# Warm-up matmuls before the table look-ups, a separate PSUM bank pair for the first unit with later selects, and GpSimd products in the one-hot ring's memory

A Trainium2 kernel in raw Bass, reviewed for correctness before it was run.

## The reference

~~~python
import numpy as np
import jax
import jax.numpy as jnp
def _softmax(x, axis=-1):
    return jax.nn.softmax(x, axis=axis)
def _gelu(x):
    return jax.nn.gelu(x, approximate=True)
def _silu(x):
    return jax.nn.silu(x)
def _sigmoid(x):
    return jax.nn.sigmoid(x)
def _layernorm(x, axis=-1, eps=1e-05):
    m = jnp.mean(x, axis=axis, keepdims=True)
    v = jnp.var(x, axis=axis, keepdims=True)
    return (x - m) / jnp.sqrt(v + eps)
def _scatter_add(tgt, idx, src, axis=0):
    return tgt.at[idx].add(src)
def _segment_sum(src, seg, n):
    return jax.ops.segment_sum(src, seg, n)
kernel_name = 'mk_dlrm_tower_d1_rec_r8_8823ed'
def setup_inputs(seed: int=0):
    np.random.seed(seed)
    _w = jnp.asarray
    def _rec_inputs():
        import jax
        import jax.numpy as jnp
        _tk = jax.random.key(seed)
        dense_ctx = jax.random.normal(jax.random.fold_in(_tk, 190), (2048, 16), jnp.float32)
        ids = jnp.stack([jax.random.randint(jax.random.fold_in(_tk, 200 + f), (2048,), 0, v, jnp.int32) for f, v in enumerate([12500, 1000, 1250, 1000, 1000, 12500, 1250, 125000, 125000, 12500, 12500, 1000, 1250, 125000, 1250, 125000, 1250, 125000, 1000, 1250, 1250, 1250, 1250, 1000, 1000, 1250, 12500, 125000, 12500, 125000, 125000, 125000])], axis=1)
        tbl_0 = 0.05 * jax.random.normal(jax.random.fold_in(_tk, 500 + 0), (12500, 16), jnp.float32)
        tbl_1 = 0.05 * jax.random.normal(jax.random.fold_in(_tk, 500 + 1), (1000, 16), jnp.float32)
        tbl_2 = 0.05 * jax.random.normal(jax.random.fold_in(_tk, 500 + 2), (1250, 16), jnp.float32)
        tbl_3 = 0.05 * jax.random.normal(jax.random.fold_in(_tk, 500 + 3), (1000, 16), jnp.float32)
        tbl_4 = 0.05 * jax.random.normal(jax.random.fold_in(_tk, 500 + 4), (1000, 16), jnp.float32)
        tbl_5 = 0.05 * jax.random.normal(jax.random.fold_in(_tk, 500 + 5), (12500, 16), jnp.float32)
        tbl_6 = 0.05 * jax.random.normal(jax.random.fold_in(_tk, 500 + 6), (1250, 16), jnp.float32)
        tbl_7 = 0.05 * jax.random.normal(jax.random.fold_in(_tk, 500 + 7), (125000, 16), jnp.float32)
        tbl_8 = 0.05 * jax.random.normal(jax.random.fold_in(_tk, 500 + 8), (125000, 16), jnp.float32)
        tbl_9 = 0.05 * jax.random.normal(jax.random.fold_in(_tk, 500 + 9), (12500, 16), jnp.float32)
        tbl_10 = 0.05 * jax.random.normal(jax.random.fold_in(_tk, 500 + 10), (12500, 16), jnp.float32)
        tbl_11 = 0.05 * jax.random.normal(jax.random.fold_in(_tk, 500 + 11), (1000, 16), jnp.float32)
        tbl_12 = 0.05 * jax.random.normal(jax.random.fold_in(_tk, 500 + 12), (1250, 16), jnp.float32)
        tbl_13 = 0.05 * jax.random.normal(jax.random.fold_in(_tk, 500 + 13), (125000, 16), jnp.float32)
        tbl_14 = 0.05 * jax.random.normal(jax.random.fold_in(_tk, 500 + 14), (1250, 16), jnp.float32)
        tbl_15 = 0.05 * jax.random.normal(jax.random.fold_in(_tk, 500 + 15), (125000, 16), jnp.float32)
        tbl_16 = 0.05 * jax.random.normal(jax.random.fold_in(_tk, 500 + 16), (1250, 16), jnp.float32)
        tbl_17 = 0.05 * jax.random.normal(jax.random.fold_in(_tk, 500 + 17), (125000, 16), jnp.float32)
        tbl_18 = 0.05 * jax.random.normal(jax.random.fold_in(_tk, 500 + 18), (1000, 16), jnp.float32)
        tbl_19 = 0.05 * jax.random.normal(jax.random.fold_in(_tk, 500 + 19), (1250, 16), jnp.float32)
        tbl_20 = 0.05 * jax.random.normal(jax.random.fold_in(_tk, 500 + 20), (1250, 16), jnp.float32)
        tbl_21 = 0.05 * jax.random.normal(jax.random.fold_in(_tk, 500 + 21), (1250, 16), jnp.float32)
        tbl_22 = 0.05 * jax.random.normal(jax.random.fold_in(_tk, 500 + 22), (1250, 16), jnp.float32)
        tbl_23 = 0.05 * jax.random.normal(jax.random.fold_in(_tk, 500 + 23), (1000, 16), jnp.float32)
        tbl_24 = 0.05 * jax.random.normal(jax.random.fold_in(_tk, 500 + 24), (1000, 16), jnp.float32)
        tbl_25 = 0.05 * jax.random.normal(jax.random.fold_in(_tk, 500 + 25), (1250, 16), jnp.float32)
        tbl_26 = 0.05 * jax.random.normal(jax.random.fold_in(_tk, 500 + 26), (12500, 16), jnp.float32)
        tbl_27 = 0.05 * jax.random.normal(jax.random.fold_in(_tk, 500 + 27), (125000, 16), jnp.float32)
        tbl_28 = 0.05 * jax.random.normal(jax.random.fold_in(_tk, 500 + 28), (12500, 16), jnp.float32)
        tbl_29 = 0.05 * jax.random.normal(jax.random.fold_in(_tk, 500 + 29), (125000, 16), jnp.float32)
        tbl_30 = 0.05 * jax.random.normal(jax.random.fold_in(_tk, 500 + 30), (125000, 16), jnp.float32)
        tbl_31 = 0.05 * jax.random.normal(jax.random.fold_in(_tk, 500 + 31), (125000, 16), jnp.float32)
        _rk = jax.random.fold_in(_tk, 7)
        W_top1 = 0.0441942 * jax.random.normal(jax.random.fold_in(_tk, 801), (512, 512), jnp.float32)
        W_top2 = 0.0441942 * jax.random.normal(jax.random.fold_in(_tk, 802), (512, 256), jnp.float32)
        W_top3 = 0.0625 * jax.random.normal(jax.random.fold_in(_tk, 803), (256, 1), jnp.float32)
        b_top1 = jnp.zeros((512,), jnp.float32)
        b_top2 = jnp.zeros((256,), jnp.float32)
        return (dense_ctx, ids, tbl_0, tbl_1, tbl_2, tbl_3, tbl_4, tbl_5, tbl_6, tbl_7, tbl_8, tbl_9, tbl_10, tbl_11, tbl_12, tbl_13, tbl_14, tbl_15, tbl_16, tbl_17, tbl_18, tbl_19, tbl_20, tbl_21, tbl_22, tbl_23, tbl_24, tbl_25, tbl_26, tbl_27, tbl_28, tbl_29, tbl_30, tbl_31, W_top1, b_top1, W_top2, b_top2, W_top3)
    dense_ctx, ids, tbl_0, tbl_1, tbl_2, tbl_3, tbl_4, tbl_5, tbl_6, tbl_7, tbl_8, tbl_9, tbl_10, tbl_11, tbl_12, tbl_13, tbl_14, tbl_15, tbl_16, tbl_17, tbl_18, tbl_19, tbl_20, tbl_21, tbl_22, tbl_23, tbl_24, tbl_25, tbl_26, tbl_27, tbl_28, tbl_29, tbl_30, tbl_31, W_top1, b_top1, W_top2, b_top2, W_top3 = _rec_inputs()
    def _L0_rec_setup():
        import jax, jax.numpy as jnp
        import numpy as np
        def _pair_indices(num_fields: int):
            row, col = ([], [])
            for i in range(num_fields - 1):
                for j in range(i + 1, num_fields):
                    row.append(i)
                    col.append(j)
            return (np.asarray(row, dtype=np.int32), np.asarray(col, dtype=np.int32))
        key = jax.random.key(seed)
        B, F, D = (2048, 32, 16)
        x = jax.random.normal(key, (B, F, D), dtype=jnp.float32)
        return {'x': x}
    _L0_rec_all = _L0_rec_setup()
    _L0_rec_in = {k: v for k, v in _L0_rec_all.items() if k in ()}
    del _L0_rec_all
    return {'dense_ctx': dense_ctx, 'ids': ids, 'tbl_0': tbl_0, 'tbl_1': tbl_1, 'tbl_2': tbl_2, 'tbl_3': tbl_3, 'tbl_4': tbl_4, 'tbl_5': tbl_5, 'tbl_6': tbl_6, 'tbl_7': tbl_7, 'tbl_8': tbl_8, 'tbl_9': tbl_9, 'tbl_10': tbl_10, 'tbl_11': tbl_11, 'tbl_12': tbl_12, 'tbl_13': tbl_13, 'tbl_14': tbl_14, 'tbl_15': tbl_15, 'tbl_16': tbl_16, 'tbl_17': tbl_17, 'tbl_18': tbl_18, 'tbl_19': tbl_19, 'tbl_20': tbl_20, 'tbl_21': tbl_21, 'tbl_22': tbl_22, 'tbl_23': tbl_23, 'tbl_24': tbl_24, 'tbl_25': tbl_25, 'tbl_26': tbl_26, 'tbl_27': tbl_27, 'tbl_28': tbl_28, 'tbl_29': tbl_29, 'tbl_30': tbl_30, 'tbl_31': tbl_31, 'W_top1': W_top1, 'b_top1': b_top1, 'W_top2': W_top2, 'b_top2': b_top2, 'W_top3': W_top3}
def reference(dense_ctx, ids, tbl_0, tbl_1, tbl_2, tbl_3, tbl_4, tbl_5, tbl_6, tbl_7, tbl_8, tbl_9, tbl_10, tbl_11, tbl_12, tbl_13, tbl_14, tbl_15, tbl_16, tbl_17, tbl_18, tbl_19, tbl_20, tbl_21, tbl_22, tbl_23, tbl_24, tbl_25, tbl_26, tbl_27, tbl_28, tbl_29, tbl_30, tbl_31, W_top1, b_top1, W_top2, b_top2, W_top3):
    import jax
    import jax.numpy as jnp
    def _L0_rec_ref(x):
        import jax, jax.numpy as jnp
        import numpy as np
        def _pair_indices(num_fields: int):
            row, col = ([], [])
            for i in range(num_fields - 1):
                for j in range(i + 1, num_fields):
                    row.append(i)
                    col.append(j)
            return (np.asarray(row, dtype=np.int32), np.asarray(col, dtype=np.int32))
        num_fields = x.shape[1]
        row, col = _pair_indices(num_fields)
        return jnp.sum(x[:, row, :] * x[:, col, :], axis=2)
    e = jnp.stack([tbl_0[ids[:, 0]], tbl_1[ids[:, 1]], tbl_2[ids[:, 2]], tbl_3[ids[:, 3]], tbl_4[ids[:, 4]], tbl_5[ids[:, 5]], tbl_6[ids[:, 6]], tbl_7[ids[:, 7]], tbl_8[ids[:, 8]], tbl_9[ids[:, 9]], tbl_10[ids[:, 10]], tbl_11[ids[:, 11]], tbl_12[ids[:, 12]], tbl_13[ids[:, 13]], tbl_14[ids[:, 14]], tbl_15[ids[:, 15]], tbl_16[ids[:, 16]], tbl_17[ids[:, 17]], tbl_18[ids[:, 18]], tbl_19[ids[:, 19]], tbl_20[ids[:, 20]], tbl_21[ids[:, 21]], tbl_22[ids[:, 22]], tbl_23[ids[:, 23]], tbl_24[ids[:, 24]], tbl_25[ids[:, 25]], tbl_26[ids[:, 26]], tbl_27[ids[:, 27]], tbl_28[ids[:, 28]], tbl_29[ids[:, 29]], tbl_30[ids[:, 30]], tbl_31[ids[:, 31]]], axis=1)
    z = _L0_rec_ref(e)
    z = z.reshape(z.shape[0], -1)
    h = jnp.concatenate([z, dense_ctx], axis=1)
    h = jnp.maximum(h @ W_top1 + b_top1, 0.0)
    h = jnp.maximum(h @ W_top2 + b_top2, 0.0)
    y = h @ W_top3
    return y
_drawn_inputs = setup_inputs
def setup_inputs(seed=0):
    import zlib
    import numpy as np
    out = dict(_drawn_inputs(seed))
    spreads = {'b_top1': (0.0, 0.1), 'b_top2': (0.0, 0.1)}
    factors = {'tbl_0': 5.13,
     'tbl_1': 4.794,
     'tbl_2': 4.543,
     'tbl_3': 4.594,
     'tbl_4': 3.864,
     'tbl_5': 4.949,
     'tbl_6': 4.526,
     'tbl_7': 4.033,
     'tbl_8': 4.548,
     'tbl_9': 4.489,
     'tbl_10': 4.592,
     'tbl_11': 4.315,
     'tbl_12': 4.014,
     'tbl_13': 4.257,
     'tbl_14': 4.562,
     'tbl_15': 4.513,
     'tbl_16': 4.159,
     'tbl_17': 4.793,
     'tbl_18': 4.109,
     'tbl_19': 4.501,
     'tbl_20': 4.148,
     'tbl_21': 4.351,
     'tbl_22': 4.544,
     'tbl_23': 4.689,
     'tbl_24': 4.824,
     'tbl_25': 4.17,
     'tbl_26': 4.571,
     'tbl_27': 4.422,
     'tbl_28': 4.644,
     'tbl_29': 4.452,
     'tbl_30': 4.512,
     'tbl_31': 5.047}
    for name, (base, spread) in spreads.items():
        noise = np.random.default_rng([zlib.crc32(name.encode()), seed]).standard_normal(out[name].shape)
        drawn = base * np.exp(spread * noise) if base else spread * noise
        out[name] = jnp.asarray(drawn.astype(out[name].dtype))
    for name, factor in factors.items():
        out[name] = (out[name] * factor).astype(out[name].dtype)
    return out
~~~

## The kernel before

This version passed the check below.

~~~python
from contextlib import ExitStack
import concourse.bass as bass
from concourse import mybir
P = 128
B, F, D = 2048, 32, 16
N_DENSE, H1, H2 = 16, 512, 256
N_PAIRS = F * (F - 1) // 2
TILES = B // P
HALF_TILES = TILES // 2
WRAP = F // 2
CHUNK = P // F
CHUNKS = (N_PAIRS + N_DENSE) // P
LAST = N_PAIRS - (CHUNKS - 1) * P
F32 = mybir.dt.float32
BF16 = mybir.dt.bfloat16
F16 = mybir.dt.float16
I32 = mybir.dt.int32
ALU = mybir.AluOpType
ACT = mybir.ActivationFunctionType
AX = mybir.AxisListType
VOCABS = [12500, 1000, 1250, 1000, 1000, 12500, 1250, 125000, 125000, 12500, 12500, 1000, 1250, 125000, 1250, 125000,
          1250, 125000, 1000, 1250, 1250, 1250, 1250, 1000, 1000, 1250, 12500, 125000, 12500, 125000, 125000, 125000]
SMALL = [f for f in range(F) if VOCABS[f] == 1250] + [f for f in range(F) if VOCABS[f] == 1000]
LARGE = [f for f in range(F) if f not in SMALL]
FIELDS = SMALL + LARGE
BUNDLES = [[WRAP]] + [list(range(i, i + 4)) for i in range(0, WRAP, 4)]
ALONE, FOUR = 0, 1
KIND = [FOUR if len(b) > 1 else ALONE for b in BUNDLES]
CANDS = [P // (len(b) * D) for b in BUNDLES]
WIDTH = [c * D for c in CANDS]
ROWS = 125
SLICES = [max(VOCABS[SMALL[i]] for i in b) // (c * ROWS) for b, c in zip(BUNDLES, CANDS)]
SHORT = [i for b, c, n in zip(BUNDLES, CANDS, SLICES) for i in b if VOCABS[SMALL[i]] < c * n * ROWS]
SHORT_BLOCK = 96
PARTS = 3
MOST = max(n * w for n, w in zip(SLICES, WIDTH))
HB = B // 2
UNITS = 2 * len(BUNDLES)
RING = 5
ID_PLACES = 3
IDS_PER_P = WRAP * B // P
SUM_COLS = 4 * D
def mlp_input_rows():
    rows = []
    for k in range(1, F // 2 + 1):
        for i in range(F if k < F // 2 else F // 2):
            a, b = sorted((FIELDS[i], FIELDS[(i + k) % F]))
            rows.append(a * (2 * F - a - 1) // 2 + b - a - 1)
    return rows + list(range(N_PAIRS, N_PAIRS + N_DENSE))
def dlrm_tower(nc, dense, ids, small_ids, ids_dram, tables, w1, b1, w2, b2, w3, out):
    with ExitStack() as ctx:
        def sb(name, shape, dt=F32):
            return ctx.enter_context(nc.sbuf_tensor(name, shape, dt))
        def sem(name):
            return ctx.enter_context(nc.semaphore(name))
        emb = sb("emb", [P, TILES, (F + WRAP) * D])
        idx = sb("idx", [P, TILES, F], I32)
        tab = sb("tab", [ROWS, len(SMALL), MOST])
        parts = sb("parts", [ROWS, 2, 4, PARTS, MOST], BF16)
        group_of_int = sb("group_of_int", [ROWS, len(BUNDLES), max(SLICES)], I32)
        group_of = sb("group_of", [ROWS, len(BUNDLES), max(SLICES)])
        cand_int = sb("cand_int", [P, 3], I32)
        cand_of = sb("cand_of", [P, 2])
        ids_flat = [sb("id_alone", [P, B // P], I32), sb("ids_of_four", [P, IDS_PER_P], I32)]
        ids_int = [sb("int_alone", [P, 2, B // P], I32), sb("ints_of_four", [P, 2, IDS_PER_P], I32)]
        ids_f16 = [sb("f16_alone", [P, 2, B // P], F16), sb("f16_of_four", [P, 2, IDS_PER_P], F16)]
        group_ids = sb("group_ids", [P, ID_PLACES, 4, HB], F16)
        cand_ids = sb("cand_ids", [P, 2, B], F16)
        onehot = sb("onehot", [ROWS, RING, 4, HB], BF16)
        sum_cands = sb("sum_cands", [P, 2, SUM_COLS])
        prod = sb("prod", [P, CHUNKS, P * D])
        picked = prod[:, 0, :]
        z_last = sb("z_last", [P, 2, P])
        zT = sb("zT", [P, 2, CHUNKS, P])
        h1T = sb("h1T", [P, H1 // P, P])
        h2T = sb("h2T", [P, H2 // P, P])
        y = sb("y", [1, B])
        w1_sb = sb("w1_sb", [P, CHUNKS, H1])
        w2_sb = sb("w2_sb", [P, H1 // P, H2])
        w3_sb = sb("w3_sb", [P, H2 // P])
        b1_sb = sb("b1_sb", [P, H1 // P])
        b2_sb = sb("b2_sb", [P, H2 // P])
        ident = sb("ident", [P, P])
        bank = ctx.enter_context(nc.psum_tensor("bank", [P, 8, 512], F32))
        Z_BANK, H1_BANK, H2_BANK, Y_BANK = 0, 2, 4, 6
        LOOK_BANK, SMALL_BANK = 2, 6
        ids_loaded = sem("ids_loaded")
        w_loaded = sem("w_loaded")
        dense_loaded = [sem(f"dense_loaded{i}") for i in range(2)]
        ident_zeroed = sem("ident_zeroed")
        ident_ready = sem("ident_ready")
        iotas_made = sem("iotas_made")
        cand_steps = sem("cand_steps")
        sum_cands_made = sem("sum_cands_made")
        tab_zeroed = sem("tab_zeroed")
        tab_loaded = [sem(f"tab_loaded{i}") for i in range(3)]
        ids_loaded_flat = [sem(f"ids_flat_loaded{i}") for i in range(2)]
        ids_split = sem("ids_split")
        ids_converted = sem("ids_converted")
        ids_stored = [sem(f"ids_stored{i}") for i in range(2)]
        groups_loaded = [sem(f"groups_loaded{i}") for i in range(ID_PLACES)]
        cands_loaded = [sem(f"cands_loaded{i}") for i in range(2)]
        first_part = sem("first_part")
        second_part = sem("second_part")
        rests = sem("rests")
        onehot_made = sem("onehot_made")
        looked = sem("looked")
        selected = sem("selected")
        summed = sem("summed")
        small_copied = sem("small_copied")
        gathered = [sem(f"gathered{i}") for i in range(2)]
        prod_ready = sem("prod_ready")
        turned = sem("turned")
        last_prod = sem("last_prod")
        first_last = sem("first_last")
        first_turned = sem("first_turned")
        z_last_ready = sem("z_last_ready")
        dense_placed = sem("dense_placed")
        z_copied = sem("z_copied")
        h1_ready = sem("h1_ready")
        h1_done = sem("h1_done")
        h2_ready = sem("h2_ready")
        h2_done = sem("h2_done")
        y_ready = sem("y_ready")
        y_copied = sem("y_copied")
        stored = sem("stored")
        dense_v = dense.rearrange("(t p) m -> p t m", p=P)
        def slices_before(u):
            return sum(SLICES[v // 2] for v in range(u))
        def tile_turned(t):
            return (CHUNKS - 1) * (t + 2)
        block = ctx.enter_context(nc.Block())
        def part_of(q, k):
            return parts[:, q % 2, 0:len(BUNDLES[q]), k, 0:SLICES[q] * WIDTH[q]]
        def load_tables(eng, q, loaded):
            for i in BUNDLES[q]:
                x = SLICES[q] * CANDS[q]
                rows = VOCABS[SMALL[i]] // x
                eng.dma_start(tab[0:rows, i, 0:x * D], tables[SMALL[i]].rearrange("(p x) d -> p (x d)", x=x)
                              ).then_inc(loaded, 16)
        @block.sync
        def _(sp):
            flat_ids = small_ids.rearrange("f b -> (f b)")
            for kind, part in ((ALONE, flat_ids[WRAP * B:]), (FOUR, flat_ids[0:WRAP * B])):
                sp.dma_start(ids_flat[kind][:], part.rearrange("(p n) -> p n", p=P)).then_inc(ids_loaded_flat[kind], 16)
            load_tables(sp, 1, tab_loaded[1])
            def store_ids(kind):
                for k in range(2):
                    fields = ids_dram[k, WRAP:WRAP + 1, :] if kind == ALONE else ids_dram[k, 0:WRAP, :]
                    sp.dma_start(fields.rearrange("f b -> (f b)").rearrange("(p n) -> p n", p=P),
                                 ids_f16[kind][:, k, :]).then_inc(ids_stored[kind], 16)
            def load_groups(u):
                b = BUNDLES[u // 2]
                h = u % 2
                sp.dma_start(group_ids[:, u % ID_PLACES, 0:len(b), :],
                             ids_dram[0:1, b[0]:b[-1] + 1, h * HB:(h + 1) * HB].to_broadcast([P, len(b), HB])
                             ).then_inc(groups_loaded[u % ID_PLACES], 16)
            def load_cands(q):
                for k, i in enumerate(BUNDLES[q]):
                    sp.dma_start(cand_ids[k * WIDTH[q]:(k + 1) * WIDTH[q], q % 2, :],
                                 ids_dram[1, i:i + 1, :].to_broadcast([WIDTH[q], B])
                                 ).then_inc(cands_loaded[q % 2], 16)
            sp.wait_ge(ids_converted, 1)
            store_ids(ALONE)
            sp.wait_ge(ids_converted, 2)
            store_ids(FOUR)
            sp.wait_ge(ids_stored[ALONE], 32)
            load_groups(0)
            load_groups(1)
            sp.wait_ge(ids_stored[FOUR], 32)
            load_groups(2)
            load_cands(0)
            sp.wait_ge(tab_zeroed, 1)
            load_tables(sp, 2, tab_loaded[2])
            sp.wait_ge(onehot_made, slices_before(1))
            load_groups(3)
            load_cands(1)
            for q in range(3, len(BUNDLES)):
                load_tables(sp, q, tab_loaded[2])
            sp.dma_start(w1_sb[:], w1.rearrange("(c p) n -> p c n", p=P)).then_inc(w_loaded, 16)
            for t in range(2):
                sp.dma_start(z_last[:, t, LAST:P], dense_v[:, t, :]).then_inc(dense_loaded[t], 16)
            sp.dma_start(w2_sb[:], w2.rearrange("(c p) n -> p c n", p=P)).then_inc(w_loaded, 16)
            sp.dma_start(w3_sb[:], w3).then_inc(w_loaded, 16)
            sp.dma_start(b1_sb[:], b1).then_inc(w_loaded, 16)
            sp.dma_start(b2_sb[:], b2).then_inc(w_loaded, 16)
            for u in range(4, UNITS):
                sp.wait_ge(onehot_made, slices_before(u - ID_PLACES + 1))
                load_groups(u)
                if u % 2 == 0:
                    sp.wait_ge(selected, u - 2)
                    load_cands(u // 2)
            with sp.Fori(1, TILES // 2) as j:
                for s in range(2):
                    sp.wait_ge(turned, tile_turned(2 * j + s - 2))
                    sp.dma_start(z_last[:, s, LAST:P], dense_v[:, bass.ds(2 * j + s, 1), :]
                                 ).then_inc(dense_loaded[s], 16)
            sp.wait_ge(y_copied, TILES)
            sp.dma_start(out.rearrange("b o -> o b"), y[:]).then_inc(stored, 16)
            sp.wait_ge(stored, 16)
        @block.gpsimd
        def _(pool):
            nc.gpsimd.memset(ident[:], 0.0).then_inc(ident_zeroed, 1)
            pool.wait_ge(ident_zeroed, 1)
            nc.gpsimd.affine_select(out=ident[:], in_=ident[:], compare_op=ALU.not_equal, fill=1.0, base=0,
                                    pattern=[[-1, P]], channel_multiplier=1).then_inc(ident_ready, 1)
            for q, n in enumerate(SLICES):
                nc.gpsimd.iota(group_of_int[:, q, :], pattern=[[1, max(SLICES)]], base=0, channel_multiplier=n
                               ).then_inc(iotas_made, 1)
            nc.gpsimd.iota(cand_int[:, 0:1], pattern=[[1, 1]], base=0, channel_multiplier=1).then_inc(iotas_made, 1)
            pool.wait_ge(ids_loaded, 16)
            def gather(t):
                s = t % 2
                if t >= 2:
                    pool.wait_ge(gathered[s], t // 2 * 16 * len(LARGE))
                for pos, f in enumerate(LARGE, len(SMALL)):
                    nc.gpsimd.indirect_dma_start(
                        emb[:, t, pos * D:(pos + 1) * D], None, tables[f],
                        bass.IndirectOffsetOnAxis(ap=idx[:, t, f:f + 1], axis=0)).then_inc(gathered[s], 16)
            for t in range(TILES):
                gather(t)
        @block.vector
        def _(dve):
            nc.vector.memset(y[:, 1:2], 0.0).then_inc(turned, CHUNKS - 1)
            nc.vector.memset(y[:, 2:3], 0.0).then_inc(z_copied, 2)
            nc.vector.memset(y[:, 3:4], 0.0).then_inc(h1_done, 2)
            nc.vector.memset(tab[SHORT_BLOCK:ROWS, SHORT[0]:SHORT[-1] + 1, :], 0.0).then_inc(tab_zeroed, 1)
            dve.wait_ge(iotas_made, len(BUNDLES) + 1)
            nc.vector.tensor_copy(group_of[:], group_of_int[:]).then_inc(cand_steps, 1)
            for kind in (ALONE, FOUR):
                nc.vector.tensor_scalar(cand_int[:, kind + 1:kind + 2], cand_int[:, 0:1], D.bit_length() - 1,
                                        CANDS[kind] - 1, ALU.logical_shift_right, ALU.bitwise_and
                                        ).then_inc(cand_steps, 1)
            dve.wait_ge(cand_steps, 3)
            nc.vector.tensor_copy(cand_of[:], cand_int[:, 1:3]).then_inc(cand_steps, 1)
            for kind in (ALONE, FOUR):
                dve.wait_ge(ids_loaded_flat[kind], 16)
                nc.vector.tensor_scalar(ids_int[kind][:, 0, :], ids_flat[kind][:], CANDS[kind].bit_length() - 1, None,
                                        ALU.logical_shift_right).then_inc(ids_split, 1)
                nc.vector.tensor_scalar(ids_int[kind][:, 1, :], ids_flat[kind][:], CANDS[kind] - 1, None,
                                        ALU.bitwise_and).then_inc(ids_split, 1)
                dve.wait_ge(ids_split, 2 * kind + 2)
                nc.vector.tensor_copy(ids_f16[kind][:], ids_int[kind][:]).then_inc(ids_converted, 1)
            dve.wait_ge(ident_ready, 1)
            for q in (0, 1):
                nc.vector.tensor_reduce(
                    sum_cands[:, q, 0:len(BUNDLES[q]) * D].rearrange("p (i d) -> p i d", d=D),
                    ident[:].rearrange("p (i c d) -> p i d c", d=D, c=CANDS[q]), AX.X, ALU.add
                    ).then_inc(sum_cands_made, 1)
            def tables_of(q):
                return tab[:, BUNDLES[q][0]:BUNDLES[q][-1] + 1, 0:SLICES[q] * WIDTH[q]]
            def rest_after_first(q):
                dve.wait_ge(first_part, q + 1)
                nc.vector.tensor_tensor(tables_of(q), tables_of(q), part_of(q, 0), ALU.subtract).then_inc(rests, 1)
            def third_part(q):
                dve.wait_ge(second_part, q + 1)
                nc.vector.tensor_tensor(part_of(q, 2), tables_of(q), part_of(q, 1), ALU.subtract).then_inc(rests, 1)
            def onehot_of(u, s):
                q = u // 2
                n = slices_before(u) + s
                if n >= RING:
                    dve.wait_ge(looked, n - RING + 1)
                nc.vector.tensor_scalar(onehot[:, n % RING, 0:len(BUNDLES[q]), :],
                                        group_ids[0:ROWS, u % ID_PLACES, 0:len(BUNDLES[q]), :],
                                        group_of[:, q, s:s + 1], None, ALU.is_equal).then_inc(onehot_made, 1)
            def select(u):
                q, h = u // 2, u % 2
                if q > 0:
                    dve.wait_ge(summed, u - 1)
                dve.wait_ge(cands_loaded[q % 2], 16 * sum(len(b) for b in BUNDLES[q % 2:q + 1:2]))
                dve.wait_ge(looked, slices_before(u + 1))
                nc.vector.scalar_tensor_tensor(
                    out=picked[:, h * HB:(h + 1) * HB].rearrange("p (g b) -> p g b", g=2),
                    in0=cand_ids[:, q % 2, h * HB:(h + 1) * HB].rearrange("p (g b) -> p g b", g=2),
                    scalar=cand_of[:, KIND[q]:KIND[q] + 1],
                    in1=bank[:, LOOK_BANK + 2 * h:LOOK_BANK + 2 * h + 2, :],
                    op0=ALU.is_equal, op1=ALU.mult).then_inc(selected, 1)
            for q in range(2):
                rest_after_first(q)
                third_part(q)
            dve.wait_ge(cand_steps, 4)
            for u in range(UNITS):
                dve.wait_ge(groups_loaded[u % ID_PLACES], 16 * (u // ID_PLACES + 1))
                n = SLICES[u // 2]
                for s in range(n):
                    if u > 0 and s == n - 1:
                        select(u - 1)
                    onehot_of(u, s)
                    if u > 2 and u % 2 == 1 and u // 2 + 1 < len(BUNDLES):
                        if s == 1:
                            rest_after_first(u // 2 + 1)
                        if s == 3:
                            third_part(u // 2 + 1)
            select(UNITS - 1)
            def products(t, c):
                k0 = 1 + c * CHUNK
                ks = CHUNK if c < CHUNKS - 1 else CHUNK - 1
                e = emb[:, bass.ds(t, 1), 0:F * D].to_broadcast([P, ks, F * D])
                w = emb[:, bass.ds(t, 1), k0 * D:(k0 + F) * D].to_broadcast([P, ks, F * D])
                shifted = bass.AP(tensor=w.tensor, offset=w.offset, ap=[w.ap[0], [D, ks], w.ap[2]])
                return nc.vector.tensor_tensor(
                    prod[:, c, 0:ks * F * D].rearrange("p (k x) -> p k x", k=ks), e, shifted, ALU.mult)
            def last_products(t):
                products(t, CHUNKS - 1)
                half_way = (CHUNK - 1) * F * D
                return nc.vector.tensor_tensor(
                    prod[:, CHUNKS - 1, half_way:LAST * D],
                    emb[:, bass.ds(t, 1), 0:F * D // 2].rearrange("p a x -> p (a x)"),
                    emb[:, bass.ds(t, 1), F * D // 2:F * D].rearrange("p a x -> p (a x)"), ALU.mult)
            def sum_of(out, c, pairs):
                return nc.vector.tensor_reduce(out, prod[:, c, 0:pairs * D].rearrange("p (a d) -> p a d", d=D),
                                               AX.X, ALU.add)
            def tile(t, place, lands):
                dve.wait_ge(gathered[place], lands * 16 * len(LARGE))
                last_products(t).then_inc(last_prod, 1)
                dve.wait_ge(turned, 3 * t + 1)
                products(t, 0).then_inc(prod_ready, 1)
                dve.wait_ge(last_prod, t)
                sum_of(z_last[:, place, 0:LAST], CHUNKS - 1, LAST).then_inc(z_last_ready, 1)
                for c in (1, 2):
                    dve.wait_ge(turned, 3 * t + c + 1)
                    products(t, c).then_inc(prod_ready, 1)
                dve.wait_ge(z_last_ready, t)
            dve.wait_ge(dense_loaded[0], 16)
            dense_pairs = prod[:, CHUNKS - 1, :].rearrange("p (a d) -> p a d", d=D)[:, LAST:P, 0]
            nc.vector.tensor_copy(dense_pairs, z_last[:, 0, LAST:P]).then_inc(dense_placed, 1)
            dve.wait_ge(small_copied, UNITS - 1)
            dve.wait_ge(gathered[0], 16 * len(LARGE))
            last_products(0).then_inc(first_last, 1)
            dve.wait_ge(summed, UNITS)
            for c in range(CHUNKS - 1):
                dve.wait_ge(turned, c + 1)
                products(0, c).then_inc(prod_ready, 1)
            dve.wait_ge(small_copied, UNITS)
            dve.wait_ge(first_turned, 1)
            with dve.Fori(0, TILES // 2 - 1) as j:
                tile(2 * j + 1, 1, j + 1)
                tile(2 * j + 2, 0, j + 2)
            tile(TILES - 1, 1, TILES // 2)
        @block.tensor
        def _(pe):
            def sum_chunk(t, s, c):
                pe.wait_ge(prod_ready, 3 * t + c + 1)
                v = prod[:, c, :].rearrange("p (a d) -> p d a", d=D)
                for d in range(D):
                    mm = nc.tensor.matmul(bank[:, Z_BANK + s % 2, c * P:(c + 1) * P], v[:, d, :], ident[:],
                                          start=(d == 0), stop=(d == D - 1), is_transpose=True)
                mm.then_inc(turned, 1)
            def sum_first_last():
                pe.wait_ge(first_last, 1)
                pe.wait_ge(dense_placed, 1)
                v = prod[:, CHUNKS - 1, :].rearrange("p (a d) -> p d a", d=D)
                for d in range(D):
                    n = P if d == 0 else LAST
                    mm = nc.tensor.matmul(bank[0:n, Z_BANK, (CHUNKS - 1) * P:], v[:, d, 0:n], ident[:],
                                          start=(d == 0), stop=(d == D - 1), is_transpose=True)
                mm.then_inc(first_turned, 1)
            def turn_last(t, s):
                pe.wait_ge(z_last_ready, t)
                pe.wait_ge(dense_loaded[s % 2], (t - s % 2) * 8 + 16)
                c = CHUNKS - 1
                nc.tensor.matmul(bank[:, Z_BANK + s % 2, c * P:(c + 1) * P], z_last[:, s % 2, :], ident[:],
                                 start=True, stop=True, is_transpose=True)
            def layer1(t, place, n):
                pe.wait_ge(h1_done, 4 * t + n + 1)
                for c in range(CHUNKS):
                    mm = nc.tensor.matmul(bank[:, H1_BANK + n % 2, 0:P], w1_sb[:, c, n * P:(n + 1) * P],
                                          zT[:, place, c, :], start=(c == 0), stop=(c == CHUNKS - 1))
                mm.then_inc(h1_ready, 1)
            def layer2(t, m):
                if m == 0:
                    pe.wait_ge(h1_done, 4 * t + 4 + 2)
                for c in range(H1 // P):
                    mm = nc.tensor.matmul(bank[:, H2_BANK + m, 0:P], w2_sb[:, c, m * P:(m + 1) * P],
                                          h1T[:, c, :], start=(c == 0), stop=(c == H1 // P - 1))
                mm.then_inc(h2_ready, 1)
            def layer3(t):
                pe.wait_ge(h2_done, 2 * t + 2)
                for c in range(H2 // P):
                    mm = nc.tensor.matmul(bank[0:1, Y_BANK, 0:P], w3_sb[:, c:c + 1],
                                          h2T[:, c, :], start=(c == 0), stop=(c == H2 // P - 1))
                mm.then_inc(y_ready, 1)
            def tile(t, place):
                pe.wait_ge(z_copied, t + 1)
                sum_chunk(t, place, 0)
                pe.wait_ge(z_copied, t + 2)
                layer1(t - 1, 1 - place, 0)
                layer1(t - 1, 1 - place, 1)
                turn_last(t, place)
                layer1(t - 1, 1 - place, 2)
                layer1(t - 1, 1 - place, 3)
                sum_chunk(t, place, 1)
                layer2(t - 1, 0)
                layer2(t - 1, 1)
                sum_chunk(t, place, 2)
                layer3(t - 1)
            def look_up(u):
                q, h = u // 2, u % 2
                n = SLICES[q]
                between = {0: [], 1: [], 2: [0, 1]}.get(u, [u - 1])
                sums = [(v, t) for v in between for t in range(HALF_TILES)]
                step = 0
                pe.wait_ge(rests, 2 * q + 2)
                if q > 0:
                    pe.wait_ge(selected, u - 1)
                for s in range(n):
                    place = (slices_before(u) + s) % RING
                    pe.wait_ge(onehot_made, slices_before(u) + s + 1)
                    for k in range(PARTS):
                        for g in range(2):
                            for i in range(len(BUNDLES[q])):
                                mm = nc.tensor.matmul(
                                    bank[i * WIDTH[q]:(i + 1) * WIDTH[q], LOOK_BANK + 2 * h + g, :],
                                    parts[:, q % 2, i, k, s * WIDTH[q]:(s + 1) * WIDTH[q]],
                                    onehot[:, place, i, g * 512:(g + 1) * 512],
                                    start=(s == 0 and k == 0), stop=(s == n - 1 and k == PARTS - 1))
                            if (k, g) == (PARTS - 1, 1):
                                mm.then_inc(looked, 1)
                            at = step - 7 if len(between) > 1 else (step - 7) // 2 if step % 2 else -1
                            if 0 <= at < len(sums):
                                sum_candidates(*sums[at])
                            step += 1
            def sum_candidates(u, t):
                q, h = u // 2, u % 2
                if t == 0:
                    pe.wait_ge(selected, u + 1)
                    if q > 0:
                        pe.wait_ge(small_copied, u - 1)
                n = len(BUNDLES[q]) * D
                sums = nc.tensor.matmul(bank[:, SMALL_BANK + h, t * SUM_COLS:t * SUM_COLS + n],
                                        picked[:, bass.ts(h * HALF_TILES + t, P)],
                                        sum_cands[:, KIND[q], 0:n], start=True, stop=True)
                if t == HALF_TILES - 1:
                    sums.then_inc(summed, 1)
            pe.wait_ge(sum_cands_made, 2)
            for u in range(UNITS):
                look_up(u)
            for t in range(HALF_TILES):
                sum_candidates(UNITS - 1, t)
            pe.wait_ge(ident_ready, 1)
            for c in range(CHUNKS - 1):
                sum_chunk(0, 0, c)
            sum_first_last()
            pe.wait_ge(w_loaded, 80)
            with pe.Fori(0, TILES // 2 - 1) as j:
                tile(2 * j + 1, 1)
                tile(2 * j + 2, 0)
            tile(TILES - 1, 1)
            pe.wait_ge(z_copied, TILES + 2)
            for n in range(H1 // P):
                layer1(TILES - 1, 1, n)
            for m in range(H2 // P):
                layer2(TILES - 1, m)
            layer3(TILES - 1)
        @block.scalar
        def _(act):
            def copy_z(t, place):
                act.wait_ge(turned, tile_turned(t))
                nc.scalar.copy(zT[:, place, :, :],
                               bank[:, Z_BANK + place, :].rearrange("p (c b) -> p c b", c=CHUNKS)
                               ).then_inc(z_copied, 1)
            def relu1(t, n):
                act.wait_ge(h1_ready, 4 * t + n + 1)
                nc.scalar.activation(h1T[:, n, :], bank[:, H1_BANK + n % 2, 0:P], ACT.Relu,
                                     bias=b1_sb[:, n:n + 1]).then_inc(h1_done, 1)
            def relu2(t, m):
                act.wait_ge(h2_ready, 2 * t + m + 1)
                nc.scalar.activation(h2T[:, m, :], bank[:, H2_BANK + m, 0:P], ACT.Relu,
                                     bias=b2_sb[:, m:m + 1]).then_inc(h2_done, 1)
            def copy_y(t):
                act.wait_ge(y_ready, t + 1)
                act.nop(nofuse=True)
                nc.scalar.copy(y[0:1, bass.ts(t, P)], bank[0:1, Y_BANK, 0:P]).then_inc(y_copied, 1)
            def tile(t, place):
                for n in range(H1 // P):
                    relu1(t - 1, n)
                for m in range(H2 // P):
                    relu2(t - 1, m)
                copy_z(t, place)
                copy_y(t - 1)
            def tables_of(q):
                return tab[:, BUNDLES[q][0]:BUNDLES[q][-1] + 1, 0:SLICES[q] * WIDTH[q]]
            def first(q):
                nc.scalar.copy(part_of(q, 0), tables_of(q)).then_inc(first_part, 1)
            def second(q):
                act.wait_ge(rests, 2 * q + 1)
                nc.scalar.copy(part_of(q, 1), tables_of(q)).then_inc(second_part, 1)
            def small_to_emb(u):
                q, h = u // 2, u % 2
                act.wait_ge(summed, u + 1)
                n = len(BUNDLES[q]) * D
                for pos in [BUNDLES[q][0]] + ([F + BUNDLES[q][0]] if KIND[q] == FOUR else []):
                    c = nc.scalar.copy(
                        emb[:, h * HALF_TILES:(h + 1) * HALF_TILES, pos * D:pos * D + n],
                        bank[:, SMALL_BANK + h, :].rearrange("p (t x) -> p t x", x=SUM_COLS)[:, :, 0:n])
                c.then_inc(small_copied, 1)
            act.dma_start(idx[:], ids.rearrange("(t p) f -> p t f", p=P)).then_inc(ids_loaded, 16)
            load_tables(act, 0, tab_loaded[0])
            act.wait_ge(tab_loaded[0], 16)
            first(0)
            second(0)
            act.wait_ge(tab_loaded[1], 16 * 4)
            first(1)
            second(1)
            for q in range(len(BUNDLES)):
                small_to_emb(2 * q)
                if q + 2 < len(BUNDLES):
                    if q == 0:
                        act.wait_ge(tab_loaded[2], 16 * 12)
                    act.wait_ge(looked, slices_before(2 * q + 2))
                    first(q + 2)
                small_to_emb(2 * q + 1)
                if q + 2 < len(BUNDLES):
                    second(q + 2)
            act.wait_ge(w_loaded, 80)
            act.wait_ge(first_turned, 1)
            copy_z(0, 0)
            with act.Fori(0, TILES // 2 - 1) as j:
                tile(2 * j + 1, 1)
                tile(2 * j + 2, 0)
            tile(TILES - 1, 1)
            for n in range(H1 // P):
                relu1(TILES - 1, n)
            for m in range(H2 // P):
                relu2(TILES - 1, m)
            copy_y(TILES - 1)
def kernel(**inputs):
    import numpy as np
    import concourse.bacc as bacc
    from concourse.bass_utils import run_bass_kernel_spmd
    nc = bacc.Bacc("TRN2", target_bir_lowering=False, num_devices=1)
    arrays = {}
    def given(name, a):
        a = np.ascontiguousarray(a)
        arrays[name] = a
        return nc.dram_tensor(name, a.shape, mybir.dt.from_np(a.dtype), kind="ExternalInput").ap()
    tables = [given(f"tbl_{f}", inputs[f"tbl_{f}"]) for f in range(F)]
    assert [inputs[f"tbl_{f}"].shape[0] for f in range(F)] == VOCABS
    small_ids = np.asarray(inputs["ids"]).T[SMALL]
    args = dict(small_ids=given("small_ids", small_ids), dense=given("dense", inputs["dense_ctx"]), ids=given("ids", inputs["ids"]),
                tables=tables)
    args["w1"] = given("w1", np.asarray(inputs["W_top1"])[mlp_input_rows()])
    args["w2"] = given("w2", inputs["W_top2"])
    for short, name in (("b1", "b_top1"), ("b2", "b_top2"), ("w3", "W_top3")):
        args[short] = given(short, np.asarray(inputs[name]).reshape(-1, P).T)
    args["ids_dram"] = nc.dram_tensor("small_ids_f16", (2, len(SMALL), B), F16, kind="Internal").ap()
    out = nc.dram_tensor("y_out", (B, 1), F32, kind="ExternalOutput").ap()
    dlrm_tower(nc, out=out, **args)
    r = run_bass_kernel_spmd(nc, [arrays], core_ids=[0])
    return r.results[0]["y_out"]
~~~

## The change

The change aims to have TensorE busy before the real look-ups and to let the first two look-up units run back to back without waiting for a select on VectorE. Unit 0 accumulates in the Z banks, so unit 2 may start in banks 2 and 3 at once, and the selects of units 0 and 1 move into unit 2. The first tile's last chunk is transposed ahead of its other chunks, and bundle 0's table load is issued before the id load. At the end GpSimd multiplies tile 15's embeddings into the memory of the finished one-hot ring, at the size of two product chunks.

~~~diff
--- before.py
+++ after.py
@@ -38,8 +38,9 @@
 UNITS = 2 * len(BUNDLES)
 RING = 5
 ID_PLACES = 3
 IDS_PER_P = WRAP * B // P
+WARM_UP = (22, 9)
 SUM_COLS = 4 * D
 def mlp_input_rows():
     rows = []
     for k in range(1, F // 2 + 1):
@@ -65,9 +66,11 @@
         ids_int = [sb("int_alone", [P, 2, B // P], I32), sb("ints_of_four", [P, 2, IDS_PER_P], I32)]
         ids_f16 = [sb("f16_alone", [P, 2, B // P], F16), sb("f16_of_four", [P, 2, IDS_PER_P], F16)]
         group_ids = sb("group_ids", [P, ID_PLACES, 4, HB], F16)
         cand_ids = sb("cand_ids", [P, 2, B], F16)
-        onehot = sb("onehot", [ROWS, RING, 4, HB], BF16)
+        onehot_all = sb("onehot", [P, RING, 4, HB], BF16)
+        onehot=onehot_all[0:ROWS]
+        late_prod = onehot_all[:].rearrange("p r i b -> p (r i b)").bitcast(F32).rearrange("p (c x) -> p c x", x=P * D)
         sum_cands = sb("sum_cands", [P, 2, SUM_COLS])
         prod = sb("prod", [P, CHUNKS, P * D])
         picked = prod[:, 0, :]
         z_last = sb("z_last", [P, 2, P])
@@ -126,8 +129,10 @@
         stored = sem("stored")
         dense_v = dense.rearrange("(t p) m -> p t m", p=P)
         def slices_before(u):
             return sum(SLICES[v // 2] for v in range(u))
+        def look_bank(u):
+            return Z_BANK if u == 0 else LOOK_BANK + 2 * (u % 2)
         def tile_turned(t):
             return (CHUNKS - 1) * (t + 2)
         block = ctx.enter_context(nc.Block())
         def part_of(q, k):
@@ -218,8 +223,14 @@
                         emb[:, t, pos * D:(pos + 1) * D], None, tables[f],
                         bass.IndirectOffsetOnAxis(ap=idx[:, t, f:f + 1], axis=0)).then_inc(gathered[s], 16)
             for t in range(TILES):
                 gather(t)
+            pool.wait_ge(gathered[1], TILES // 2 * 16 * len(LARGE))
+            pool.wait_ge(looked, slices_before(UNITS))
+            pool.wait_ge(small_copied, UNITS)
+            lv = late_prod
+            nc.gpsimd.tensor_tensor(lv[:, 0, :].rearrange("p (k x) -> p k x", k=4), emb[:, 15:16, 0:F * D].to_broadcast([P, 4, F * D]), emb[:, 15:16, 0:F * D].to_broadcast([P, 4, F * D]), ALU.mult)
+            nc.gpsimd.tensor_tensor(lv[:, 1, :].rearrange("p (k x) -> p k x", k=4), emb[:, 15:16, 0:F * D].to_broadcast([P, 4, F * D]), emb[:, 15:16, 0:F * D].to_broadcast([P, 4, F * D]), ALU.mult)
         @block.vector
         def _(dve):
             nc.vector.memset(y[:, 1:2], 0.0).then_inc(turned, CHUNKS - 1)
             nc.vector.memset(y[:, 2:3], 0.0).then_inc(z_copied, 2)
@@ -272,9 +283,9 @@
                 nc.vector.scalar_tensor_tensor(
                     out=picked[:, h * HB:(h + 1) * HB].rearrange("p (g b) -> p g b", g=2),
                     in0=cand_ids[:, q % 2, h * HB:(h + 1) * HB].rearrange("p (g b) -> p g b", g=2),
                     scalar=cand_of[:, KIND[q]:KIND[q] + 1],
-                    in1=bank[:, LOOK_BANK + 2 * h:LOOK_BANK + 2 * h + 2, :],
+                    in1=bank[:, look_bank(u):look_bank(u) + 2, :],
                     op0=ALU.is_equal, op1=ALU.mult).then_inc(selected, 1)
             for q in range(2):
                 rest_after_first(q)
                 third_part(q)
@@ -282,10 +293,12 @@
             for u in range(UNITS):
                 dve.wait_ge(groups_loaded[u % ID_PLACES], 16 * (u // ID_PLACES + 1))
                 n = SLICES[u // 2]
                 for s in range(n):
-                    if u > 0 and s == n - 1:
+                    if u > 2 and s == n - 1:
                         select(u - 1)
+                    if u == 2 and s >= n - 2:
+                        select(s - (n - 2))
                     onehot_of(u, s)
                     if u > 2 and u % 2 == 1 and u // 2 + 1 < len(BUNDLES):
                         if s == 1:
                             rest_after_first(u // 2 + 1)
@@ -400,18 +413,18 @@
                 between = {0: [], 1: [], 2: [0, 1]}.get(u, [u - 1])
                 sums = [(v, t) for v in between for t in range(HALF_TILES)]
                 step = 0
                 pe.wait_ge(rests, 2 * q + 2)
-                if q > 0:
+                if u > 2:
                     pe.wait_ge(selected, u - 1)
                 for s in range(n):
                     place = (slices_before(u) + s) % RING
                     pe.wait_ge(onehot_made, slices_before(u) + s + 1)
                     for k in range(PARTS):
                         for g in range(2):
                             for i in range(len(BUNDLES[q])):
                                 mm = nc.tensor.matmul(
-                                    bank[i * WIDTH[q]:(i + 1) * WIDTH[q], LOOK_BANK + 2 * h + g, :],
+                                    bank[i * WIDTH[q]:(i + 1) * WIDTH[q], look_bank(u) + g, :],
                                     parts[:, q % 2, i, k, s * WIDTH[q]:(s + 1) * WIDTH[q]],
                                     onehot[:, place, i, g * 512:(g + 1) * 512],
                                     start=(s == 0 and k == 0), stop=(s == n - 1 and k == PARTS - 1))
                             if (k, g) == (PARTS - 1, 1):
@@ -431,17 +444,24 @@
                                         picked[:, bass.ts(h * HALF_TILES + t, P)],
                                         sum_cands[:, KIND[q], 0:n], start=True, stop=True)
                 if t == HALF_TILES - 1:
                     sums.then_inc(summed, 1)
+            def warm_up(times):
+                for _ in range(times):
+                    nc.tensor.matmul(bank[:, LOOK_BANK, 0:P], ident[:], ident[:], start=True, stop=True)
+            pe.wait_ge(ident_ready, 1)
+            warm_up(WARM_UP[0])
+            look_up(0)
+            look_up(1)
+            warm_up(WARM_UP[1])
             pe.wait_ge(sum_cands_made, 2)
-            for u in range(UNITS):
+            for u in range(2, UNITS):
                 look_up(u)
             for t in range(HALF_TILES):
                 sum_candidates(UNITS - 1, t)
-            pe.wait_ge(ident_ready, 1)
+            sum_first_last()
             for c in range(CHUNKS - 1):
                 sum_chunk(0, 0, c)
-            sum_first_last()
             pe.wait_ge(w_loaded, 80)
             with pe.Fori(0, TILES // 2 - 1) as j:
                 tile(2 * j + 1, 1)
                 tile(2 * j + 2, 0)
@@ -493,10 +513,10 @@
                     c = nc.scalar.copy(
                         emb[:, h * HALF_TILES:(h + 1) * HALF_TILES, pos * D:pos * D + n],
                         bank[:, SMALL_BANK + h, :].rearrange("p (t x) -> p t x", x=SUM_COLS)[:, :, 0:n])
                 c.then_inc(small_copied, 1)
+            load_tables(act, 0, tab_loaded[0])
             act.dma_start(idx[:], ids.rearrange("(t p) f -> p t f", p=P)).then_inc(ids_loaded, 16)
-            load_tables(act, 0, tab_loaded[0])
             act.wait_ge(tab_loaded[0], 16)
             first(0)
             second(0)
             act.wait_ge(tab_loaded[1], 16 * 4)
~~~

## The check

The check is the build for the chip, then a run in the instruction-level simulator with its race detector on. The run must end, and the outputs must be finite and agree with the reference within bounds. The ways it can end:

A. it passes
B. a data race: two accesses to the same memory (SBUF, PSUM or DRAM) that nothing orders, a PSUM bank conflict among them
C. a semaphore race: a wait that different increments can meet, or an increment or clear that is not ordered with a wait and can change what the wait sees
D. deadlock or hang: instructions wait on each other for ever, whether the build finds the cycle, the simulator stops, or the run times out
E. NaN or inf turns up in an output or on the way
F. wrong values: finite, but they differ from the reference by more than the check allows
G. a read of memory that was never written or still holds another tile's data, or an access out of bounds
H. the build refuses the kernel: no space, an operand or instruction that the hardware rules do not allow, or a check of the builder such as low-precision accumulation
I. the chip stops the program with an error

## The review, before the run

Constants: `SLICES` is [1, 5, 5, 5, 4], `UNITS` is 10, and `slices_before` for u = 0..10 is 0, 1, 2, 7, 12, 17, 22, 27, 32, 36, 40.

**PSUM banks.** Unit 0 now uses banks 0-1, unit 1 uses banks 4-5, and unit 2 uses banks 2-3.
- Both warm-ups write bank 2. No other engine reads it before `select(2)`, and look_up(2) restarts it with `start=True` on the same in-order engine.
- Dropping unit 2's wait (`if u > 2`) is safe, because banks 2-3 then hold only warm-up output.
- look_up(3) reuses banks 4-5 after `selected >= 2`, so `select(1)` has finished reading them.
- Banks 0-1 are next written by `sum_first_last` and later chunks. PE has passed many `selected` waits by then, so the read in `select(0)` is ordered.
- Bundle 0 is 128 wide, so `select(0)` and `select(1)` read fully written banks.

**Moved selects.** In unit 2, n = 5, so s = 3 runs `select(0)` and s = 4 runs `select(1)`. Unit 3 still runs `select(2)`. Each unit is selected once, in order.

**Deadlock.**
- PE's look_up(2) first needs `selected >= 1` after step 7, in slice 1, and `selected >= 2` after step 15, in slice 2.
- DVE reaches `select(0)` after one-hots 2, 3 and 4, which need no ring wait (n < 5). `select(0)` needs `looked >= 1`.
- One-hot 5 needs `looked >= 1`. `select(1)` and one-hot 6 need `looked >= 2`. Look-ups 0 and 1 supply both, and they wait for no select.
- One-hot 7 needs `looked >= 3`, posted at step 5, before PE's first select wait.
- SP's load_cands(2) waits for `selected >= 2`. `select(1)` needs only the first `load_cands`, so no cycle forms.
- ACT's first(2) and second(2) need `summed` 1 and 2, from steps 14 and 22 of look_up(2). The one-hots those steps need are made in unit 2.

**Counts and reuse.** `select(0)` waits for `cands_loaded[0] >= 16`. The next increments come only after `selected >= 2`, so they cannot satisfy it early. `select(2)` overwrites half of `picked` after `summed >= 1`.

**Reordered first tile.** `sum_first_last` needs `first_last` and `dense_placed`. DVE posts both without needing a chunk transpose from PE. `small_copied >= 9` comes from unit 8, which is summed inside look_up(9). The Trainium skill's PSUM page says a starting matmul clears a bank's written-bits, not its data. Complete groups in disjoint columns may therefore run in either order. `copy_z(0, 0)` waits for both `first_turned` and `turned >= 6`.

**GpSimd tail.**
- `late_prod` views 5*4*1024 bf16 as 10240 fp32, which is 5 × 2048, so the shapes fit.
- The multiplies write ring places 0 and 1 after `looked >= 40`, the exact total. DVE's one-hot writes are ordered through PE.
- emb tile 15 is complete: gathers reach 8*16*15 = 1920, and `small_copied >= 10` covers all 17 small fields.
- Nothing reads the products, so the numerics of the output are untouched. GpSimd touches no PSUM here.
- Widening `onehot` to 128 partitions costs no space, because the allocator reserves all partitions anyway.

**Start-up.** `ident` is complete before the warm-up (`pe.wait_ge(ident_ready, 1)`). `sum_cands_made` is still waited for before its first use in look_up(2). Swapping the two ACT loads leaves their semaphores separate.

**Least trusted.** The `late_prod` line, whose `.bitcast(F32)` changes element size on a rearranged view and depends on the builder accepting it. The view is contiguous and the last dimension even, so it should. Second is the unsynchronised rewriting of bank 2 by warm-ups. The Trainium skill's TensorE page has matmuls complete in program order, and the existing accumulation chains already rely on that.

Chances: A 88%, B 3%, C 1%, D 2%, E 0.5%, F 1%, G 0.5%, H 3.5%, I 0.5%.

Forecast: A

## The result

The version passed the check.

## An earlier try

An earlier version of this change failed with a data race:

~~~text
RaceCondition: Single-core race (core 0)
READ(emb) without proper synchronization with prior op WRITE(emb) which is Activation instruction #25, but this READ is only synchronized with Activation instructions through #24.
Prior Instruction I-2851 : ACT TensorCopy wait:S[summed]>=8 out=[dt.float32@emb_set+6272:[[12288, 128], [768, 8], [1, 64]]] in=[dt.float32@bank_set+3584:[[4096, 128], [1, 512]]] 
Current Instruction I-903 :  PL TensorTensor wait:S[looked]>=40 out=[dt.float32@onehot_set:[[10240, 128], [1, 2048]]] in=[dt.float32@emb_set+11520:[[12288, 128], [0, 4], [1, 512]], dt.float32@emb_set+11520:[[12288, 128], [0, 4], [1, 512]]] op=AluOpType.mult 
~~~

From that version to this one:

~~~diff
--- before.py
+++ after.py
@@ -39,7 +39,7 @@
 RING = 5
 ID_PLACES = 3
 IDS_PER_P = WRAP * B // P
-WARM_UP = (22, 22)
+WARM_UP = (22, 9)
 SUM_COLS = 4 * D
 def mlp_input_rows():
     rows = []
@@ -130,6 +130,8 @@
         dense_v = dense.rearrange("(t p) m -> p t m", p=P)
         def slices_before(u):
             return sum(SLICES[v // 2] for v in range(u))
+        def look_bank(u):
+            return Z_BANK if u == 0 else LOOK_BANK + 2 * (u % 2)
         def tile_turned(t):
             return (CHUNKS - 1) * (t + 2)
         block = ctx.enter_context(nc.Block())
@@ -223,9 +225,8 @@
             for t in range(TILES):
                 gather(t)
             pool.wait_ge(gathered[1], TILES // 2 * 16 * len(LARGE))
-            late = nc
             pool.wait_ge(looked, slices_before(UNITS))
-            e = emb[:, 15, 0:F * D]
+            pool.wait_ge(small_copied, UNITS)
             lv = late_prod
             nc.gpsimd.tensor_tensor(lv[:, 0, :].rearrange("p (k x) -> p k x", k=4), emb[:, 15:16, 0:F * D].to_broadcast([P, 4, F * D]), emb[:, 15:16, 0:F * D].to_broadcast([P, 4, F * D]), ALU.mult)
             nc.gpsimd.tensor_tensor(lv[:, 1, :].rearrange("p (k x) -> p k x", k=4), emb[:, 15:16, 0:F * D].to_broadcast([P, 4, F * D]), emb[:, 15:16, 0:F * D].to_broadcast([P, 4, F * D]), ALU.mult)
@@ -283,7 +284,7 @@
                     out=picked[:, h * HB:(h + 1) * HB].rearrange("p (g b) -> p g b", g=2),
                     in0=cand_ids[:, q % 2, h * HB:(h + 1) * HB].rearrange("p (g b) -> p g b", g=2),
                     scalar=cand_of[:, KIND[q]:KIND[q] + 1],
-                    in1=bank[:, LOOK_BANK + 2 * h:LOOK_BANK + 2 * h + 2, :],
+                    in1=bank[:, look_bank(u):look_bank(u) + 2, :],
                     op0=ALU.is_equal, op1=ALU.mult).then_inc(selected, 1)
             for q in range(2):
                 rest_after_first(q)
@@ -293,8 +294,10 @@
                 dve.wait_ge(groups_loaded[u % ID_PLACES], 16 * (u // ID_PLACES + 1))
                 n = SLICES[u // 2]
                 for s in range(n):
-                    if u > 0 and s == n - 1:
+                    if u > 2 and s == n - 1:
                         select(u - 1)
+                    if u == 2 and s >= n - 2:
+                        select(s - (n - 2))
                     onehot_of(u, s)
                     if u > 2 and u % 2 == 1 and u // 2 + 1 < len(BUNDLES):
                         if s == 1:
@@ -411,7 +414,7 @@
                 sums = [(v, t) for v in between for t in range(HALF_TILES)]
                 step = 0
                 pe.wait_ge(rests, 2 * q + 2)
-                if q > 0:
+                if u > 2:
                     pe.wait_ge(selected, u - 1)
                 for s in range(n):
                     place = (slices_before(u) + s) % RING
@@ -420,7 +423,7 @@
                         for g in range(2):
                             for i in range(len(BUNDLES[q])):
                                 mm = nc.tensor.matmul(
-                                    bank[i * WIDTH[q]:(i + 1) * WIDTH[q], LOOK_BANK + 2 * h + g, :],
+                                    bank[i * WIDTH[q]:(i + 1) * WIDTH[q], look_bank(u) + g, :],
                                     parts[:, q % 2, i, k, s * WIDTH[q]:(s + 1) * WIDTH[q]],
                                     onehot[:, place, i, g * 512:(g + 1) * 512],
                                     start=(s == 0 and k == 0), stop=(s == n - 1 and k == PARTS - 1))
@@ -444,7 +447,7 @@
                     sums.then_inc(summed, 1)
             def warm_up(times):
                 for _ in range(times):
-                    nc.tensor.matmul(bank[:, Z_BANK, 0:P], ident[:], ident[:], start=True, stop=True)
+                    nc.tensor.matmul(bank[:, LOOK_BANK, 0:P], ident[:], ident[:], start=True, stop=True)
             pe.wait_ge(ident_ready, 1)
             warm_up(WARM_UP[0])
             look_up(0)
@@ -511,8 +514,8 @@
                         emb[:, h * HALF_TILES:(h + 1) * HALF_TILES, pos * D:pos * D + n],
                         bank[:, SMALL_BANK + h, :].rearrange("p (t x) -> p t x", x=SUM_COLS)[:, :, 0:n])
                 c.then_inc(small_copied, 1)
+            load_tables(act, 0, tab_loaded[0])
             act.dma_start(idx[:], ids.rearrange("(t p) f -> p t f", p=P)).then_inc(ids_loaded, 16)
-            load_tables(act, 0, tab_loaded[0])
             act.wait_ge(tab_loaded[0], 16)
             first(0)
             second(0)
~~~

## Which parts matter

Each of these was run through the same check:

- the change without its part at lines 413 to 436 (from `bank[i * WIDTH[q]:(i + 1) * WIDTH[q], LOOK_BANK + 2 * h + g, :],`) of the kernel before: read memory that it had not written, or went out of bounds ("RuntimeError: Attempt to read data for psum tensor bank (id: 1) accessed memory that's uninitialized")
- the change without its part at lines 440 to 498 (from `pe.wait_ge(ident_ready, 1)`) of the kernel before: passed the check

## Why

**The GpSimd read of `emb` is the place that an earlier try got wrong.** The two added multiplies read `emb[:, 15:16, 0:F * D]`. Gathers write the large fields of that tile, and ScalarE's `small_to_emb` writes the small ones. Directly before them, the earlier try waited only for `gathered[1]` and `looked >= 40`.

The tool named an ACT copy to `emb_set+6272`. That offset is 8*768 + 128, so the copy covers tiles 8 to 15 from field position 8. Together with `summed>=8` this is unit 7. The read at 11520 is 15*768, tile 15, so the two overlap.

`looked` is posted by TensorE, so it carries ScalarE's work only as far as TensorE has waited for it, directly or through another engine. The last such wait before `looked` reaches 40 is `pe.wait_ge(small_copied, u - 1)` in `sum_candidates(8, 0)`, inside look_up(9). It waits for 7, which covers units 0 to 6. Units 7 and 9, which write tile 15, were open.

This matches "only synchronized with Activation instructions through #24". With ACT's two DMA starts counted first, #24 is unit 6's second copy and #25 is unit 7's first. `pool.wait_ge(small_copied, UNITS)` waits for all ten units.

**Unit 0's PSUM banks.** TensorE writes unit 0 through `bank[i * WIDTH[q]:(i + 1) * WIDTH[q], look_bank(u) + g, :]`. VectorE reads it through `in1=bank[:, look_bank(u):look_bank(u) + 2, :]`. Both call one helper, and `dve.wait_ge(looked, slices_before(u + 1))` orders them.

The run without the TensorE side shows what a mismatch does. Unit 0 goes back to banks 2 and 3, `select(0)` still reads banks 0 and 1, and the simulator stops on an uninitialized PSUM read. That left-out part also holds the warm-ups, but the bank mismatch explains the message.

**Unit 2 without its wait.** `if u > 2` lets look_up(2) start in banks 2 and 3 before any select. Only warm-up output is there, written by the same engine earlier in its order. With unit 0 still in banks 2 and 3, look_up(2) could overwrite results that `select(0)` had not read (not run).

**The second warm-up.** It comes after look_up(0), so it must avoid unit 0's banks. The earlier try warmed up in `Z_BANK`, which was free then. In this version that target would overwrite columns 0 to 127 of unit 0's first bank (not run). `bank[:, LOOK_BANK, 0:P]` avoids it.

**Progress.** VectorE reaches `select(0)` after one-hots 2, 3 and 4, whose numbers are below `RING`. `select(0)` and `select(1)` need `looked` at 1 and 2, and look_up(0) and look_up(1) supply both without waiting for a select. TensorE first waits for `selected` at step 7 of look_up(2), so these waits close no cycle.

**Memory of the ring.** The multiplies write ring places 0 and 1 after `looked >= 40`, the total of all slices. Nothing reads them afterwards.

**The reorders are not needed for the pass.** The run without the part starting at `pe.wait_ge(ident_ready, 1)` before the first chunks also passed. That part holds the moved `sum_first_last()` and the swapped ACT loads.

**Not settled.** The moved selects and the dropped wait were not run one at a time. The earlier try differs in several places from this version; its message picks out the `emb` read, but the run would not show any later fault behind it.

## On a chip

The simulator pass does not show whether 22 and 9 warm-up matmuls bring the array to full clock on a chip. The Trainium skill's TensorE page says the clock gate follows a free-running activity window rather than a count of matmuls, so the gain may vary from run to run. No chip run is shown.

## The review in hindsight

The forecast was right. The deciding step was "emb tile 15 is complete: gathers reach 8*16*15 = 1920, and `small_copied >= 10` covers all 17 small fields". The earlier try, which lacked that second wait, raced exactly there. The deadlock count over unit 2 and the bank ledger (0-1, 4-5, 2-3) also hold, and the run with the matmul's bank line left out confirms that writer and reader must agree.

The review gave least trust to the `.bitcast(F32)` view, which the builder accepted. On the `emb` read it was right, but it did not say that `looked >= 40` alone reaches only `small_copied >= 7`, through `pe.wait_ge(small_copied, u - 1)` at unit 8. That count shows that the `small_copied` wait is essential. The review also placed the warm-ups in bank 2 without saying that the second one, if it wrote `Z_BANK`, could overwrite part of unit 0's result before `select(0)` read it (not run).

## What to carry to other kernels

When an engine gets a new read of a shared buffer, list every engine and DMA that writes the range and find a wait for each one. A semaphore from a third engine covers another engine's writes only as far as that third engine had waited, directly or through others, before it posted, so count that number. When a result moves to another PSUM bank, move the matmul and its reader through one expression; with only the reader moved, the run above read unwritten memory.
